# A change to a kernel

A Trainium2 kernel in raw Bass. Each change is traced through the code before it is run; then its result is given, and at the end why.

## The inputs

From the reference program:

~~~python
kernel_name = 'mk_xattn_seq_d4_seqx_r8_91b437'
~~~

The reference program's inputs, by name, type and shape:

~~~text
x: float32 [32, 64, 128]
ctx_1024: float32 [32, 64, 128]
mask_SxS2_ik0: int32 [64, 64]
mask_Bx1x1xS2_if1: int32 [32, 1, 1, 64]
mask_Bx1xSxS2_ff0: float32 [32, 1, 64, 64]
L0_xattn_Wq: float32 [128, 128]
L0_xattn_bq: float32 [128]
L0_xattn_Wk: float32 [128, 128]
L0_xattn_bk: float32 [128]
L0_xattn_Wv: float32 [128, 128]
L0_xattn_bv: float32 [128]
L0_xattn_Wo: float32 [128, 128]
L0_xattn_bo: float32 [128]
L0_xattn_ln_gamma: float32 [128]
L0_xattn_ln_beta: float32 [128]
L1_xattn_self_wq: float32 [128, 128]
L1_xattn_self_bq: float32 [128]
L1_xattn_self_wk: float32 [128, 128]
L1_xattn_self_bk: float32 [128]
L1_xattn_self_wv: float32 [128, 128]
L1_xattn_self_bv: float32 [128]
L1_xattn_self_wo: float32 [128, 128]
L1_xattn_self_bo: float32 [128]
L1_xattn_cross_wq: float32 [128, 128]
L1_xattn_cross_bq: float32 [128]
L1_xattn_cross_wk: float32 [128, 128]
L1_xattn_cross_bk: float32 [128]
L1_xattn_cross_wv: float32 [128, 128]
L1_xattn_cross_bv: float32 [128]
L1_xattn_cross_wo: float32 [128, 128]
L1_xattn_cross_bo: float32 [128]
L1_xattn_ff_w1: float32 [128, 512]
L1_xattn_ff_b1: float32 [512]
L1_xattn_ff_w2: float32 [512, 128]
L1_xattn_ff_b2: float32 [128]
L1_xattn_n1_g: float32 [128]
L1_xattn_n1_b: float32 [128]
L1_xattn_n2_g: float32 [128]
L1_xattn_n2_b: float32 [128]
L1_xattn_n3_g: float32 [128]
L1_xattn_n3_b: float32 [128]
L2_xattn_Wt: float32 [128, 128]
L2_xattn_bt: float32 [128]
L2_xattn_Wv: float32 [128, 128]
L2_xattn_bv: float32 [128]
L2_xattn_Wg: float32 [128, 256]
L2_xattn_bg: float32 [128]
L2_xattn_gamma: float32 [128]
L2_xattn_beta: float32 [128]
L3_xattn_ln1_w: float32 [128]
L3_xattn_ln2_w: float32 [128]
L3_xattn_Wq: float32 [128, 1024]
L3_xattn_Wk: float32 [128, 256]
L3_xattn_Wv: float32 [128, 256]
L3_xattn_Wo: float32 [1024, 128]
L3_xattn_Wgate: float32 [128, 512]
L3_xattn_Wup: float32 [128, 512]
L3_xattn_Wdown: float32 [512, 128]
~~~

## The kernel

This version passes the check below. Parts that the changes do not touch are left out, as marked.

~~~python
from contextlib import ExitStack
import numpy as np
import concourse.bass as bass
from concourse import mybir
F32 = mybir.dt.float32
BF16 = mybir.dt.bfloat16
I32 = mybir.dt.int32
ALU = mybir.AluOpType
ACT = mybir.ActivationFunctionType
AX = mybir.AxisListType
B, S, D = 32, 64, 128
H, DH = 16, 8
GB = 4
GT = GB * S
NG = B // GB
# ... lines 16 to 20 left out
FT = FF // 128
NKV, HD3 = 4, 64
NQ3 = H // 2
MASKED = -float(2 ** 60)
LN_EPS, RMS_EPS, Q_EPS = 1e-5, 1e-6, 1e-5
RMS_SCALE = D ** -0.5
SC8 = float(DH) ** -0.5
CV = {n: i for i, n in enumerate(
    ["g0", "b0"] + [f"{k}{p}" for p in range(NPH) for k in ("bq", "bk")] + [f"b1_{i}" for i in range(FT)]
    + ["bt", "bvis", "bg", "ln1", "ln2"] + [f"hm{c}" for c in range(4)])}
RV = {n: i for i, n in enumerate(["bo0", "bo1", "bo2", "b2", "g1", "be1", "g2", "be2", "g3", "be3", "g4", "be4", "bv0", "bv1", "bv2"])}
BV = RV["bv0"]
C_ID, C_E2, C_SA, C_SB, C_S2, C_ROPEQ, C_COS, C_SIN, C_END = 0, 128, 256, 384, 512, 640, 768, 832, 896
NSEL = 5
NK3 = NKV * HD3
RG = 4
VIS = 8
WARM = 10
S_BANK, PT_BANK, A_BANK, N_BANK, SUM_BANK = (0, 1, 2, 3), (4, 5), 6, 7, 5
# ... lines 40 to 45 stand in the diff
    c[p, C_ID + p] = 1.0
    for col in range(128):
        c[p % S == col % S, C_E2 + col] = 1.0
        c[p % 32 == col % S, C_SA + col] = 1.0
        c[p % 32 == col % S - 32, C_SB + col] = 1.0
        c[p % 32 == col // S, C_S2 + col] = 1.0
    inv = (np.float32(1.0) / np.float32(10000.0) ** (np.arange(0, HD3, 2, dtype=np.float32) / np.float32(HD3)))
    ang = np.arange(S, dtype=np.float32)[:, None] * inv[None, :].astype(np.float32)
    ang = np.concatenate([ang, ang], -1)
    cos, sin = np.cos(ang).T.astype(np.float32), np.sin(ang).T.astype(np.float32)
    sin = np.concatenate([-sin[:HD3 // 2], sin[HD3 // 2:]], 0)
    c[:, C_ROPEQ:C_ROPEQ + 2 * S] = np.tile(np.concatenate([cos, -sin], 1), (2, 1)) * np.float32(HD3 ** -0.5)
    c[:, C_COS:C_COS + HD3] = np.concatenate([cos.T, cos.T], 0)
    c[:, C_SIN:C_SIN + HD3] = np.concatenate([sin.T, sin.T], 0)
    return c
def build(nc, dr, out):
    with ExitStack() as ctx:
# ... lines 63 to 69 left out
        k3 = wide[:, 4096:7168].rearrange("p (g c a k) -> p g c a k", g=KEPT, c=2, a=2)
# ... lines 71 to 82 left out
        q3 = [[t.rearrange("p (c m q) -> p c m q", c=2, m=4) for t in half]
              for half in ((wide[:, 0:2048], ctx_tok[:, :, :].rearrange("p n d -> p (n d)")),
                           (blocks[:, 1024:3072], q3x[:, :]))]
        kcs = sb("kcs", [128, TG, NK3])
# ... lines 87 to 98 left out
        wv3 = sb("wv3", [128, NKV * HD3])
# ... lines 100 to 166 left out
        kc = sb("kc", [128, TG, NK3])
        ks = wa[:, :, :, :].rearrange("p a b c -> p (a b c)")[:, FT * GT:FT * GT + TG * NK3]\
# ... lines 169 to 179 left out
        rsm = sb("rsm", [128, 2, TG])
        ps = ctx.enter_context(nc.psum_tensor("ps", [128, 8, 512], F32))
        ident = cst[:, C_ID:C_ID + 128]
        N, QSUM = ps[:, N_BANK, :], ps[:, SUM_BANK, :]
        def a_bank(w):
            return ps[:, N_BANK if w == 1 else A_BANK, :]
        def col(name):
            i = CV[name]
            return cv[:, i:i + 1]
        head_masks = cv[:, CV["hm0"]:CV["hm0"] + 4]
        def row(name, n=TG):
            return rv[:, RV[name], :].unsqueeze(1).to_broadcast([128, n, D])
        names = """ld_x0 ld_x1 ld_x ld_small ld_cst ld_bv ld_rv ld_w0 ld_wa ld_ctx0 ld_ctx ld_w ld_m ld_w3 cst_bf quant q_sum q_abs q_gam q_gc ones_set eps_set pz
            ln0_mv ln0_ve ln0_nm ln0_c ln0_s ln0_r ln0 mc_set m_bias
            pe_in act_in pe_qk act_q act_k pool_k act_rk pe_v dve_v pe_s dve_max pe_sm act_exp pe_pt act_pt pe_pv dve_ot
            dve_rc dve_atok dve_at pe_o pool_res dve_y dve_st dve_mv dve_ve pool_r pool_yn pool_yg pool_x
# ... lines 196 to 209 stand in the diff
            (("s0", 0), ("s1", 0), ("l_in", 2), ("s0", 1), ("s1", 1), ("in", 1), ("k", 2), ("v", 2), ("l_text", 2),
             ("t0", 0), ("q0", 1), ("q1", 1), ("t1", 0), ("l_gate", 2)),
# ... lines 212 to 218 stand in the diff
        LAST = (("s0", 0), ("s1", 0), ("m_in", -1), ("pv0", -1), ("pv1", -1), ("mg0", -1), ("mu0", -1), ("out", -1),
                ("mg1", -1), ("t0", 0), ("t1", 0), ("mu1", -1))
# ... lines 221 to 227 stand in the diff
        RAMP = (("q0", 0), ("q1", 0), ("q2", 0), ("q3", 0))
        PER_UNIT = {"s0": "s3a", "s1": "s3a", "t0": "t3e", "t1": "t3e", "pv0": "pv3e", "pv1": "pv3e"}
        UNITS = (*PER_UNIT, "out", "n_in", "ng", "nu", "nd")
        BY_ACT = ("in", "l_in", "l_text", "l_gate", "l_back", "k", "kt", "ks", "v", "m_in", "n_in")
        def half(r, h):
            steps = LAST if (r, h) == (NG - 1, 1) else (OPENING if r == 0 else SECOND if r == 1 else HALVES)[h]
            uses = [(what, 2 * r + h + d if what in UNITS else r + d) for what, d in steps]
            return [(what, i) for what, i in uses if 0 <= i < (2 * NG if what in UNITS else NG)]
        order = [*EARLY, *RAMP, *(use for r in ROUNDS for h in range(2) for use in half(r, h)), *CLOSING]
        NEARLY = len(EARLY)
        slot = {use: n for n, use in enumerate(order)}
        def filled(what, g):
            return sum(w not in PER_UNIT for w, _ in order[:slot[what, g] + 1])
        def ring_bank(n):
            return (4, 7)[n % 2] if n < NEARLY else RING3[(n - NEARLY) % len(RING3)]
# ... lines 243 to 246 left out
        def released(what, i):
            if what in PER_UNIT:
                return sm[PER_UNIT[what]], 2 * i + int(what[-1]) + 1
            mine = what in BY_ACT
            return (sm["a_use" if mine else "d_use"],
                    sum(w not in PER_UNIT and (w in BY_ACT) == mine for w, _ in order[:slot[what, i] + 1]))
# ... lines 253 to 259 left out
        def _(eng):
            x_v = dr["x_tok"].rearrange("(n p) d -> p n d", p=128)
            wa_v = wa[:, :, :, :].rearrange("p a b c -> p (a b c)")
            eng.dma_start(wa_v[:, 0:4 * 128], dr["wa"][:, 0:4 * 128]).then_inc(sm["ld_w0"], 16)
            eng.dma_start(x_all[:, 0:TG, :], x_v[:, 0:TG, :]).then_inc(sm["ld_x0"], 16)
            eng.dma_start(ctx_t[:, 0:2 * GT], dr["ctx_t"][:, 0:2 * GT]).then_inc(sm["ld_ctx0"], 16)
            eng.dma_start(x_all[:, TG:2 * TG, :], x_v[:, TG:2 * TG, :]).then_inc(sm["ld_x1"], 16)
            eng.dma_start(rv[:, BV:, :].rearrange("p a b -> p (a b)"), dr["rv"][:, BV * D:].partition_broadcast(128))\
               .then_inc(sm["ld_bv"], 16)
            eng.dma_start(x_all[:, 2 * TG:NT, :], x_v[:, 2 * TG:NT, :]).then_inc(sm["ld_x"], 16)
            eng.dma_start(ctx_t[:, 2 * GT:], dr["ctx_t"][:, 2 * GT:]).then_inc(sm["ld_ctx"], 16)
            eng.dma_start(rv[:, 0:BV, :].rearrange("p a b -> p (a b)"), dr["rv"][:, 0:BV * D].partition_broadcast(128))\
               .then_inc(sm["ld_rv"], 16)
            eng.dma_start(wa_v[:, 4 * 128:], dr["wa"][:, 4 * 128:]).then_inc(sm["ld_wa"], 16)
            eng.dma_start(cst[:, 128:], dr["cst"][:, 128:]).then_inc(sm["ld_cst"], 16)
            eng.wait_ge(sm["mc_set"], 1)
            for r in range(RG):
                eng.dma_start(mself[32 * r:32 * r + 32, :, :], dr["mask_self"].rearrange("(s r) k -> r s k", s=2))\
                   .then_inc(sm["ld_m"], 16)
                eng.dma_start(mcross[32 * r:32 * r + 2, :, :], dr["mask_cross"].rearrange("(n b) k -> b n k", b=2))\
                   .then_inc(sm["ld_m"], 16)
            eng.dma_start(w1[:, :], dr["w1"]).then_inc(sm["ld_w"], 16)
            eng.dma_start(w2[:, :, :], dr["w2"].rearrange("(t p) n -> p t n", p=128)).then_inc(sm["ld_w"], 16)
            eng.dma_start(wl2[:, :, :].rearrange("p a b -> p (a b)"), dr["wl2"]).then_inc(sm["ld_w"], 16)
            m3_src = dr["mask_l3"].rearrange("b q k -> q b k")
            for half in range(2):
                eng.dma_start(m3[half * S:(half + 1) * S, :, :], m3_src).then_inc(sm["ld_w3"], 16)
            eng.dma_start(ctx_tok[:, :, :], dr["ctx_tok"].rearrange("(n p) d -> p n d", p=128)).then_inc(sm["ld_w3"], 16)
            for t, n in ((wq3[:, :, :].rearrange("p a b -> p (a b)"), "wq3"),
                         (wk3[:, :], "wk3"),
                         (wv3[:, :], "wv3"), (wo3[:, :, :].rearrange("p a b -> p (a b)"), "wo3"),
                         (wg3[:, :, :].rearrange("p a b -> p (a b)"), "wg3"),
# ... lines 292 to 301 stand in the diff
            eng.wait_ge(sm["st_out"], 16 * (NG + 1))
        LD_W3 = 16 * 9
        LD_M = 16 * 2 * RG
        @block.tensor
        def _(pe):
            mm = nc.tensor.matmul
            pe.wait_ge(sm["ones_set"], 1)
            for i in range(WARM):
                if i == WARM - 4:
                    pe.wait_ge(sm["q_abs"], 1)
                    mm(QSUM[:, 0:4], ones[:, :], qs[:, :], start=True, stop=True).then_inc(sm["q_sum"], 1)
                mm(ps[:, S_BANK[i % 4], 0:128], ones[:, :], ones[:, :], start=True, stop=True)
            pe.wait_ge(sm["ld_small"], 32)
            def transposes_in(w):
                ph, g = divmod(w, NG)
                if ph == 0:
# ... lines 318 to 508 left out
            weigh_values(NW - 1)
            mlp_up(0)
            project_out(NW - 2)
            mlp_in(1)
            mlp_up(1)
            mlp_in(2)
            mlp_down(0)
            project_out(NW - 1)
            def part_in(what, g):
                if what == "in":
                    pe.wait_ge(sm["h_n"], g + 1)
                    src = [hn[:, g % 2, i, :] for i in range(TG)]
                elif what == "m_in":
                    pe.wait_ge(sm["m_n"], g + 1)
                    src = [hm[:, g % 2, i, :] for i in range(TG)]
                elif what in ("kt", "ks"):
# ... lines 525 to 531 stand in the diff
                    src = [x_all[:, TG * g + i, :] for i in range(TG)]
                else:
                    pe.wait_ge(sm["g_f"], g + 1)
                    src = [fus[:, g % 2, i * 128:i * 128 + 128] for i in range(TG)]
                bank = bank_of(what, g)
                for i, a in enumerate(src):
                    ins = nc.tensor.transpose(bank[:, i * 128:i * 128 + 128], a, ident)
                return ins
            def part_q(g, i):
                if i == 0:
                    pe.wait_ge(*released("in", g))
                for j in range(2):
                    ins = mm(bank_of(f"q{i}", g)[:, j * GT:j * GT + GT], wq3[:, 2 * i + j, :], hn_t[:, g % 2, :],
                             start=True, stop=True, skip_group_check=True)
                return ins
            def part_kv(what, g):
                pe.wait_ge(sm["w_ln"], 2)
# ... lines 549 to 553 left out
            def part_out(n):
                g, u = divmod(n, TG)
                pe.wait_ge(sm["pv3e"], 2 * (n + 1))
# ... lines 557 to 560 left out
            def part_text(g):
                pe.wait_ge(*released("l_in", g))
                return mm(bank_of("l_text", g)[:, 0:GT], wl2[:, 0, :], xl_t[:, g % 2, :], start=True, stop=True)
            def part_gate(g):
                pe.wait_ge(*released("l_text", g))
# ... lines 566 to 571 left out
            def part_gate_up(g, j, i):
                if (j, i) == (0, 0):
                    pe.wait_ge(*released("m_in", g))
# ... lines 575 to 582 left out
            def token_gate_up(what, n):
                pe.wait_ge(*released("n_in", n))
# ... lines 585 to 588 left out
            def token_down(n):
                pe.wait_ge(*released("nu", n))
# ... lines 591 to 594 left out
            def part_down(g):
                pe.wait_ge(*released("mu1", g))
# ... lines 597 to 601 left out
            def take_bank(what, i):
                n = slot[what, i]
                bank = ring_bank(n)
                if before(n) is not None:
                    pe.wait_ge(*released(*order[before(n)]))
# ... lines 607 to 618 left out
            def fill(what, g):
                take_bank(what, g)
                if what in ("in", "m_in", "kt", "ks", "l_in", "l_back"):
# ... lines 622 to 628 left out
                elif what == "l_text":
# ... lines 630 to 634 left out
                elif what == "n_in":
                    ins = token_in(g)
                elif what == "nd":
                    ins = token_down(g)
                elif what in ("ng", "nu"):
                    ins = token_gate_up(what, g)
                else:
                    ins = part_gate_up(g, "gu".index(what[1]), int(what[2]))
                ins.then_inc(sm["p_use"], 1)
            def scores3(n):
                g, u = divmod(n, TG)
                gs = g % 2
                banks = [bank_of("s0", n), bank_of("s1", n)]
                for j in range(2):
                    take_bank(f"s{j}", n)
                toks = [slice((2 * u + b) * S, (2 * u + b) * S + S) for b in range(2)]
# ... lines 651 to 657 stand in the diff
                        for i in range(2):
                            for b in range(2):
                                cols = slice(((2 * a + i) * 2 + b) * S, ((2 * a + i) * 2 + b) * S + S)
                                for h in range(2):
                                    for j in range(2):
                                        rows = slice(j * S, j * S + S)
                                        ins = mm(banks[j][h * S:h * S + S, cols], q3[gs][a][rows, c, 2 * i + h, toks[b]],
                                                 k3[rows, g % KEPT, c, a, toks[b]],
                                                 start=(a, c, i, b) == (0, 0, 0, 0), stop=True, skip_group_check=True)
                ins.then_inc(sm["s3"], 1)
            def transpose3(t):
                take_bank(f"t{t % 2}", t // 2)
                pe.wait_ge(sm["s3n"], t + 1)
                bank = bank_of(f"t{t % 2}", t // 2)
                for c in range(4):
                    ins = nc.tensor.transpose(bank[:, c * 128:c * 128 + 128], probs[:, t % 2, c * 128:c * 128 + 128], ident)
                ins.then_inc(sm["t3"], 1)
            def values3(n):
                g, u = divmod(n, TG)
                take_bank("pv0", n)
                take_bank("pv1", n)
                pe.wait_ge(sm["t3e"], 2 * n + 2)
                if u == 0:
                    pe.wait_ge(*released("v", g))
                for a in range(2):
                    for j in range(2):
                        for b in range(2):
                            rows = slice(b * S, b * S + S)
                            ins = mm(bank_of(f"pv{b}", n)[j * S:j * S + S, a * 256:a * 256 + 256],
                                     v3[g % KEPT][rows, u, (2 * a + j) * HD3:(2 * a + j) * HD3 + HD3],
                                     probs_t[rows, j, a * 256:a * 256 + 256], start=True, stop=True, skip_group_check=True)
                ins.then_inc(sm["pv3"], 1)
            def use_bank(what, i):
                if what == "s0":
                    scores3(i)
                elif what == "pv0":
# ... lines 694 to 698 left out
            for g in range(2, NG):
                mlp_up(g)
                for use in EARLY_A.get(g, ()):
# ... lines 702 to 710 left out
            for r in ROUNDS:
                for h in range(2):
                    for use in half(r, h):
# ... lines 714 to 717 left out
        def _(act):
# ... lines 719 to 796 left out
            def scale_weights():
                act.wait_ge(sm["ld_w3"], LD_W3)
                for wt in (wk3, wv3):
                    A_(wt[:, :], wt[:, :], ACT.Copy, scale=col("ln1")).then_inc(sm["w_ln"], 1)
            def context_squares(n):
                if n >= 2:
                    act.wait_ge(sm["c_sq"], n - 1)
                A_(sq[:, n % 2, :], ctx_tok[:, n, :], ACT.Square, accum_out=ssc[:, n:n + 1]).then_inc(sm["c_sq"], 1)
# ... lines 805 to 838 left out
            def l2_exp(g):
                gs = g % 2
                act.wait_ge(sm["g_max2"], g + 1)
                act.wait_ge(*released("l_gate", g))
# ... lines 843 to 854 left out
            def sq3(g):
                if g == 0:
                    act.wait_ge(sm["c_sq"], NT)
                if g >= 2:
                    act.wait_ge(sm["h_n"], g - 1)
                act.wait_ge(sm["g_x"], g + 1)
                for i in range(TG):
                    if g >= 1:
                        act.wait_ge(sm["h_sq"], TG * (g - 1) + i + 1)
                    A_(sq[:, i, :], x_all[:, TG * g + i, :], ACT.Square, scale=RMS_SCALE, accum_out=ss3[:, g % 2, i, 0:1]).then_inc(sm["h_sq"], 1)
            def m_sq(g):
                act.wait_ge(*released("out", TG * g + 1))
# ... lines 867 to 873 left out
            def token_square(n):
                act.wait_ge(*released("out", n))
# ... lines 876 to 879 left out
            def token_rms(n):
                gs, i = (NG - 1) % 2, n % 2
                act.wait_ge(sm["m_r"], n - NG + 2)
                act.wait_ge(sm["p_use"], filled("m_in", NG - 3))
                A_(hm[:, gs, i, :], x_all[:, n, :], ACT.Copy, scale=rsm[:, gs, i:i + 1]).then_inc(sm["m_n"], 1)
            def token_tanh(n):
                act.wait_ge(sm["p_use"], filled("ng", n))
                A_(th[n % 2], bank_of("ng", n), ACT.Tanh, scale=0.5).then_inc(sm["m_th"], 1)
            def rms(g):
                gs = g % 2
                act.wait_ge(sm["h_r"], g + 1)
                if g >= 2:
                    act.wait_ge(sm["p_use"], filled("in", g - 2))
                for i in range(TG):
                    ins = A_(hn[:, gs, i, :], x_all[:, TG * g + i, :], ACT.Copy, scale=rs3[:, gs, i:i + 1])
                ins.then_inc(sm["h_n"], 1)
            def m_rms(g):
                act.wait_ge(sm["m_r"], g + 1)
                if g >= 2:
                    act.wait_ge(sm["p_use"], filled("m_in", g - 2))
# ... lines 900 to 902 left out
            def read(what, g):
                bank = bank_of(what, g)
                gs = g % 2
                act.wait_ge(sm["p_use"], filled(what, g))
                if what == "in":
                    ins = A_(hn_t[:, gs, :], bank[:, 0:GT], ACT.Copy, scale=col("ln1"))
                elif what == "m_in":
                    ins = A_(hm_t[:, gs, :], bank[:, 0:GT], ACT.Copy, scale=col("ln2"))
                elif what == "n_in":
                    ins = A_(hm_t[:, (NG - 1) % 2, g % 2 * 128:g % 2 * 128 + 128], bank[:, 0:128], ACT.Copy, scale=col("ln2"))
                elif what == "l_in":
                    if g >= 2:
                        act.wait_ge(sm["g_f"], g - 1)
                    ins = A_(xl_t[:, gs, :], bank[:, 0:GT], ACT.Copy)
                elif what == "l_text":
                    ins = A_(tp_t[:, gs, :], bank[:, 0:GT], ACT.Identity, bias=col("bt"))
                elif what == "l_gate":
                    if g >= 2:
                        act.wait_ge(sm["g_gp"], g - 1)
                    ins = A_(agp[:, gs, :], bank, ACT.Copy)
                elif what == "l_back":
                    if g >= 2:
                        act.wait_ge(sm["g_yn"], g - 1)
                    ins = A_(fused[:, gs, :], bank[:, 0:GT], ACT.Copy)
                elif what in ("kt", "ks"):
                    if g >= KEPT:
                        act.wait_ge(sm["s3"], TG * (g - KEPT + 1))
                    ins = A_(k3[:, g % KEPT, ("kt", "ks").index(what), :, :].rearrange("p a k -> p (a k)"), bank, ACT.Copy)
                else:
                    act.wait_ge(sm["c_r"], 1)
                    if what == "k" and g >= 1:
                        act.wait_ge(sm["d_kc"], g)
                    if what == "v" and g >= KEPT:
                        act.wait_ge(sm["pv3"], TG * (g - KEPT + 1))
                    dst = kk if what == "k" else v3[g % KEPT]
                    for t in range(TG):
                        n = TG * g + t
                        ins = A_(dst[:, t, :], bank[:, t * NK3:t * NK3 + NK3], ACT.Copy, scale=rsc[:, n:n + 1])
                ins.then_inc(sm["a_use"], 1)
            def m_tanh(g, i):
                act.wait_ge(sm["p_use"], filled(f"mg{i}", g))
                A_(th[i], bank_of(f"mg{i}", g), ACT.Tanh, scale=0.5).then_inc(sm["m_th"], 1)
            def exps3(t):
                act.wait_ge(sm["s3x"], t + 1)
                A_(p3[:, t % 3, :], p3[:, t % 3, :], ACT.Exp).then_inc(sm["s3e"], 1)
            def evac_t3(t):
                act.wait_ge(sm["t3"], t + 1)
                if t >= 2:
                    act.wait_ge(sm["pv3"], t // 2)
                A_(probs_t[:, t % 2, :], bank_of(f"t{t % 2}", t // 2), ACT.Copy).then_inc(sm["t3e"], 1)
            def evac_pv3(t):
                g, u = divmod(t, GB)
                act.wait_ge(sm["pv3"], t // 2 + 1)
                if g >= 2 and u == 0:
                    act.wait_ge(sm["p_use"], filled("out", TG * (g - 2) + 1))
                A_(a3_t[:, g % 2, :, u * S:u * S + S], bank_of(f"pv{t % 2}", t // 2).rearrange("p (a q) -> p a q", q=S), ACT.Copy)\
                    .then_inc(sm["pv3e"], 1)
            def opening():
                A_(first_exp[:, :], neghalf[:, 0:1], ACT.Exp)
                sq3(1)
                read("l_in", 2)
# ... lines 964 to 970 left out
                read("l_text", 2)
                exps3(2)
                exps3(3)
                evac_t3(1)
                read("l_gate", 2)
                l2_exp(2)
                evac_pv3(0)
                evac_pv3(1)
                read("kt", 1)
                read("ks", 1)
                evac_t3(2)
                l2_tanh(2)
            def joining():
                evac_t3(3)
                read("l_back", 2)
                evac_pv3(2)
# ... lines 987 to 996 stand in the diff
                m_sq(0)
                read("l_gate", 3)
                evac_t3(4)
                read("in", 2)
                l2_exp(3)
                evac_t3(5)
                m_rms(0)
            def first_half(r):
                n = 2 * r
                live, older = r < NG, 0 <= n - 1 < 2 * NG
                if older:
                    evac_t3(2 * n - 1)
                if r < NG - 1:
                    sq3(r + 1)
                if older:
                    evac_pv3(2 * n - 2)
                    evac_pv3(2 * n - 1)
                if r + 2 < NG:
                    read("l_in", r + 2)
# ... lines 1016 to 1020 left out
                if r + 2 < NG:
                    read("l_text", r + 2)
# ... lines 1023 to 1035 left out
                if 0 <= r - 1 < NG:
                    m_rms(r - 1)
            def second_half(r):
                n = 2 * r + 1
                live = r < NG
                if live:
                    evac_pv3(2 * n - 2)
                    evac_pv3(2 * n - 1)
                if 0 <= r - 1 < NG:
                    read("m_in", r - 1)
                if r + 2 < NG:
                    l2_tanh(r + 2)
                if live:
                    exps3(2 * n)
                if r + 2 < NG:
                    read("kt", r + 2)
# ... lines 1052 to 1058 stand in the diff
                if r + 2 < NG:
                    read("l_back", r + 2)
                evac_t3(2 * n)
                if 0 <= r - 1 < NG:
                    m_tanh(r - 1, 1)
            def closing():
                n = NT - 1
                read("m_in", NG - 2)
                evac_pv3(2 * n - 2)
                evac_pv3(2 * n - 1)
                exps3(2 * n)
                exps3(2 * n + 1)
                m_tanh(NG - 2, 0)
                m_tanh(NG - 2, 1)
                token_square(n - 1)
                evac_t3(2 * n)
# ... lines 1075 to 1081 left out
                token_rms(n)
                read("n_in", n)
                token_tanh(n)
            gelu(2)
            f_in(3)
            read("k", 0)
            read("l_in", 0)
            gelu(3)
            read("v", 0)
            read("l_text", 0)
            f_in(4)
            read("l_gate", 0)
            read("l_in", 1)
            gelu(4)
            read("l_text", 1)
            f_in(5)
# ... lines 1098 to 1104 stand in the diff
            gelu(5)
            read("k", 1)
            read("l_back", 0)
            f_in(7)
            l2_tanh(1)
            gelu(6)
            read("v", 1)
            read("l_back", 1)
            sq3(0)
            rms(0)
            read("in", 0)
            gelu(7)
            opening()
            joining()
            second_half(1)
            for r in ROUNDS[2:-1]:
# ... lines 1121 to 1125 left out
        def _(dve):
# ... lines 1127 to 1134 left out
            V.tensor_reduce(qs[:, :], wa[:, 0, :, :], AX.X, ALU.add, apply_absolute_value=True).then_inc(sm["q_abs"], 1)
            def ln0(g):
# ... lines 1137 to 1145 left out
                V.tensor_reduce(veps[:, g % 2, :], mv[:, g % 2, :, 1:3], AX.X, ALU.add).then_inc(sm["ln0_ve"], 1)
                if g < 2:
                    V.tensor_reduce(nmean[:, g, :], mv[:, g, :, 0:1], AX.X, ALU.add, negate=True).then_inc(sm["ln0_nm"], 1)
            def scales():
                dve.wait_ge(sm["q_sum"], 1)
                for n, (scale, add) in enumerate(((1.0, 0.0), (0.5, 0.5 * Q_EPS), (-0.5, -0.5 * Q_EPS))):
                    V.tensor_scalar(qg[:, n, :], QSUM[:, 0:4], scale / (D * D), add, ALU.mult, ALU.add).then_inc(sm["q_gam"], 1)
                dve.wait_ge(sm["q_gam"], 3)
            def quantise(i):
# ... lines 1155 to 1163 left out
                V.tensor_tensor(w, w, pos, ALU.add).then_inc(sm["quant"], 1)
# ... lines 1165 to 1174 left out
            def visual_sums(i):
# ... lines 1176 to 1179 left out
                V.tensor_reduce(vpool[:, b], ctx_t[:, :].rearrange("p (b k) -> p b k", k=S)[:, b, :], AX.X, ALU.add)\
                    .then_inc(sm["v_sum"], 1)
            def evac_v(w):
# ... lines 1183 to 1188 left out
                for j in range(2):
                    for b2 in range(2):
# ... lines 1191 to 1194 left out
                        ins = V.tensor_tensor(dst.rearrange("p (t m) d -> p t m d", t=TG), src,
                                              bias.unsqueeze(1).to_broadcast([S, TG, NP, DH]), ALU.add)
# ... lines 1197 to 1225 left out
            def layer_norm(src, n, s, gs, st=st, mv=mv, veps=veps):
# ... lines 1227 to 1232 left out
                V.tensor_reduce(veps[:, gs, :], mv[:, gs, :, 1:3], AX.X, ALU.add).then_inc(sm[s + "ve"], 1)
            def residual(w):
# ... lines 1235 to 1239 left out
                if ph == 0:
                    V.tensor_tensor(x_all[:, TG * g:TG * g + TG, :], src, resb[:, ws, :, :], ALU.add)\
# ... lines 1242 to 1246 left out
                V.tensor_tensor(y[:, ws, :, :], src, resb[:, ws, :, :], ALU.add).then_inc(sm["dve_y"], 1)
# ... lines 1248 to 1250 left out
            def pass_rows(w):
# ... lines 1252 to 1261 left out
                for t in range(TG):
                    V.scalar_tensor_tensor(x_all[:, TG * g + t, :], yg[:, gs, t, :], rstd[:, gs, t:t + 1],
                                           rv[:, RV[f"be{ph}"], :], ALU.mult, ALU.add).then_inc(sm[("pool_yg", "pool_x")[t]], 1)
            def ffn_sum(g):
# ... lines 1266 to 1272 left out
                V.tensor_tensor(y[:, gs, :, :], ps[:, DOWN_BANK, 0:GT].rearrange("p (t d) -> p t d", d=D),
                                resb[:, gs, :, :], ALU.add).then_inc(sm["f_y"], 1)
                dve.wait_ge(sm["f_y"], g + 1)
                layer_norm(lambda t: y[:, gs, t, :], g, "f_", gs)
            def ffn_rows(g):
# ... lines 1278 to 1284 left out
                for t in range(TG):
                    ins = V.scalar_tensor_tensor(x_all[:, TG * g + t, :], yg[:, gs, t, :], rstd[:, gs, t:t + 1],
                                                 rv[:, RV["be3"], :], ALU.mult, ALU.add)
                ins.then_inc(sm["f_x"], 1)
            def context_mean():
                dve.wait_ge(sm["c_sq"], NT)
                V.tensor_scalar(msc[:, :], ssc[:, :], 1.0 / D, RMS_EPS, ALU.mult, ALU.add).then_inc(sm["c_ms"], 1)
# ... lines 1292 to 1335 left out
            def l2_max(g):
                gs = g % 2
                dve.wait_ge(*released("l_gate", g))
# ... lines 1339 to 1341 left out
                V.tensor_reduce(agm2[:, gs, :], agm[:, gs, :].unsqueeze(2).to_broadcast([128, GB, 2]), AX.X, ALU.add, negate=True).then_inc(sm["g_max2"], 1)
# ... lines 1343 to 1352 left out
            def l2_weigh(g):
                gs = g % 2
                dve.wait_ge(sm["g_sig"], g + 1)
                V.scalar_tensor_tensor(wvis[:, gs, :], gate[:, gs, :], 1.0, ex[:, gs, :, :].rearrange("p b k -> p (b k)"),
                                       ALU.add, ALU.mult).then_inc(sm["g_w"], 1)
            def l2_stats(g):
                dve.wait_ge(*released("l_back", g))
# ... lines 1360 to 1369 left out
            def l2_rows(g):
# ... lines 1371 to 1377 left out
                for t in range(TG):
                    V.scalar_tensor_tensor(x_all[:, TG * g + t, :], yn2[:, gs, t, :], rstd2[:, gs, t:t + 1],
                                           rv[:, RV["be4"], :], ALU.mult, ALU.add).then_inc(sm[("g_yg", "g_x")[t]], 1)
            def rms_mean(g):
                dve.wait_ge(sm["h_sq"], TG * g + TG)
                V.tensor_reduce(ms3[:, g % 2, :], ss3[:, g % 2, :, :], AX.X, ALU.add)\
                    .then_inc(sm["h_ms"], 1)
            def m_rms_mean(g):
                dve.wait_ge(sm["m_sq"], TG * g + TG)
                V.tensor_reduce(msm[:, g % 2, :], ssm[:, g % 2, :, :], AX.X, ALU.add)\
                    .then_inc(sm["m_ms"], 1)
            def read_q(g, i):
                if g >= 2 and i == 0:
                    dve.wait_ge(sm["s3"], TG * (g - 1))
# ... lines 1392 to 1394 left out
                return V.tensor_tensor(q3[g % 2][i // 2][:, :, m:m + 2, :].rearrange("p c m (b q) -> p c (m b) q", q=S),
                                       bank_of(f"q{i}", g).rearrange("p (b q) -> p b q", q=S).unsqueeze(1)
                                       .to_broadcast([128, 2, 2 * GB, S]), tab, ALU.mult)
            def rotate_k(g):
                dve.wait_ge(*released("k", g))
                if g >= 1:
                    dve.wait_ge(sm["d_kr"], g)
                    dve.wait_ge(sm["p_use"], filled("kt", g - 1))
                half = HD3 // 2
                k = kk[:, :, :].rearrange("p t (n d) -> p (t n) d", d=HD3)
                kcv = kc[:, :, :].rearrange("p t (n d) -> p (t n) d", d=HD3)
                ksv = ks[:, :, :].rearrange("p t (n d) -> p (t n) d", d=HD3)
                n = TG * NKV
                V.tensor_tensor(kcv, k, cst[:, C_COS:C_COS + HD3].unsqueeze(1).to_broadcast([128, n, HD3]), ALU.mult)
                for j in range(2):
                    tab = cst[:, C_SIN + j * half:C_SIN + j * half + half].unsqueeze(1).to_broadcast([128, n, half])
                    ins = V.tensor_tensor(ksv[:, :, j * half:j * half + half], k[:, :, (1 - j) * half:(2 - j) * half], tab,
                                          ALU.mult)
                ins.then_inc(sm["d_kc"], 1)
            def token_mean(n):
                gs, i = (NG - 1) % 2, n % 2
                dve.wait_ge(sm["m_sq"], n + 1)
                V.tensor_reduce(msm[:, gs, i:i + 1], ssm[:, gs, i:i + 1, :], AX.X, ALU.add).then_inc(sm["m_ms"], 1)
            def token_read_gate(n):
                dve.wait_ge(sm["m_th"], n + 1)
                return V.scalar_tensor_tensor(th[n % 2], th[n % 2], 1.0, bank_of("ng", n), ALU.add, ALU.mult)
            def token_read_up(n):
                dve.wait_ge(*released("ng", n))
# ... lines 1423 to 1425 left out
            def token_read_x(n):
                return V.tensor_tensor(x_all[:, n, :], bank_of("nd", n)[:, 0:128], x_all[:, n, :], ALU.add)
            def read_out(n):
                return V.tensor_tensor(x_all[:, n, :], bank_of("out", n)[:, 0:128], x_all[:, n, :], ALU.add)
            def read_x(what, g):
                xs = x_all[:, TG * g:TG * g + TG, :]
                return V.tensor_tensor(xs, bank_of(what, g)[:, 0:GT].rearrange("p (t d) -> p t d", d=D), xs, ALU.add)
            def read_gate(g, i):
                dve.wait_ge(sm["m_th"], 2 * g + i + 1)
                return V.scalar_tensor_tensor(th[i], th[i], 1.0, bank_of(f"mg{i}", g), ALU.add, ALU.mult)
            def read_up(g, i):
                dve.wait_ge(*released(f"mg{i}", g))
                return V.scalar_tensor_tensor(h3[:, 2 * i:2 * i + 2, :].rearrange("p n q -> p (n q)"), th[i], 0.5,
                                              bank_of(f"mu{i}", g), ALU.mult, ALU.mult)
            def read(what, g):
                dve.wait_ge(sm["p_use"], filled(what, g))
                if what[0] == "q":
                    ins = read_q(g, int(what[1]))
                elif what == "out":
                    ins = read_out(g)
                elif what == "md":
                    ins = read_x(what, g)
                elif what == "ng":
                    ins = token_read_gate(g)
                elif what == "nu":
                    ins = token_read_up(g)
                elif what == "nd":
                    ins = token_read_x(g)
                elif what[1] == "g":
                    ins = read_gate(g, int(what[2]))
                else:
                    ins = read_up(g, int(what[2]))
                ins.then_inc(sm["d_use"], 1)
            def smax3(t):
                dve.wait_ge(sm["s3"], t // 2 + 1)
                if t >= 3:
                    dve.wait_ge(sm["s3n"], t - 2)
# ... lines 1463 to 1466 left out
                V.tensor_tensor(slot3.rearrange("p (i n) -> p i n", i=4), bank_of(f"s{t % 2}", t // 2).rearrange("p (i n) -> p i n", i=4),
                                mask, ALU.add).then_inc(sm["s3a"], 1)
                dve.wait_ge(sm["s3a"], t + 1)
                V.tensor_reduce(mx3[:, t % 3, :], slot3.rearrange("p (a k) -> p a k", k=S), AX.X, ALU.max).then_inc(sm["s3m"], 1)
            def sum3(t):
                dve.wait_ge(sm["s3e"], t + 1)
                V.tensor_reduce(sm3[:, t % 3, :], p3[:, t % 3, :].rearrange("p (a k) -> p a k", k=S), AX.X, ALU.add)\
                    .then_inc(sm["s3s"], 1)
                dve.wait_ge(sm["s3s"], t + 1)
                V.reciprocal(rc3[:, t % 3, :], sm3[:, t % 3, :]).then_inc(sm["s3r"], 1)
            def opening():
# ... lines 1478 to 1490 left out
                read("q2", 1)
                read("q3", 1)
# ... lines 1493 to 1536 left out
            def second_half(r):
# ... lines 1538 to 1549 left out
                if r + 1 < NG:
                    read("q2", r + 1)
                if live:
                    sum3(2 * n + 1)
                if r + 1 < NG:
                    read("q3", r + 1)
# ... lines 1556 to 1625 left out
        def _(pool):
            P = nc.gpsimd
            def rsqrt(dst, src, n, done):
                P.tensor_tensor(dst, src, neghalf[:, 0:n], ALU.pow).then_inc(done, 1)
            P.memset(neghalf[:, :], -0.5).then_inc(sm["pz"], 1)
            P.memset(v_bd[:, :, :, :], 0.0).then_inc(sm["pz"], 1)
            pool.wait_ge(sm["pz"], 2)
            for j in range(2):
                P.memset(v_bd[j * S:j * S + S, :, :, 16 + j:17 + j], 1.0).then_inc(sm["pz"], 1)
                pool.wait_ge(sm["pz"], 3 + j)
            def ln0_r(g):
# ... lines 1637 to 1641 left out
                for t in range(TG):
                    ins = P.tensor_scalar(xn_all[:, TG * g + t, :], x_all[:, TG * g + t, :], mv[:, g % 2, t, 0:1],
                                          rstd[:, g % 2, t:t + 1], ALU.subtract, ALU.mult)
                ins.then_inc(sm["ln0"], 1)
            def biased_residual(w):
# ... lines 1647 to 1657 left out
                P.tensor_tensor(resb[:, w % 2, :, :], x_all[:, TG * g:TG * g + TG, :], row(f"bo{ph}"), ALU.add)\
                    .then_inc(sm["pool_res"], 1)
            def affine(ve, r, yn_s, yg_s, x_s, n, g, gs, gamma, beta):
# ... lines 1661 to 1663 left out
                for t in range(TG):
                    ins = P.tensor_scalar(yg[:, gs, t, :], y[:, gs, t, :], mv[:, gs, t, 0:1], rstd[:, gs, t:t + 1],
# ... lines 1666 to 1668 left out
            def scale_shift(done_yn, yg_s, x_s, n, g, gs, gamma, beta, yn, yg):
                pool.wait_ge(done_yn, n + 1)
                P.tensor_tensor(yg[:, gs, :, :], yn[:, gs, :, :], row(gamma), ALU.mult).then_inc(yg_s, 1)
                pool.wait_ge(yg_s, n + 1)
                P.tensor_tensor(x_all[:, TG * g:TG * g + TG, :], yg[:, gs, :, :], row(beta), ALU.add).then_inc(x_s, 1)
            def mask_k(w):
# ... lines 1675 to 1678 left out
                P.tensor_tensor(r_op[:, w % 2, c:, :], k_t[:, w % 2, :].unsqueeze(1).to_broadcast([128, 4 - c, GT]),
# ... lines 1680 to 1691 left out
            def f_res(g):
# ... lines 1693 to 1697 left out
                P.tensor_tensor(resb[:, g % 2, :, :], x_all[:, TG * g:TG * g + TG, :], row("b2"), ALU.add)\
                    .then_inc(sm["f_res"], 1)
            for w in range(NW):
                if w == NW - 2:
                    pool.wait_ge(sm["c_ms"], 1)
                    rsqrt(rsc[:, :], msc[:, :], NT, sm["c_r"])
# ... lines 1704 to 1716 left out
                rsqrt(rstd[:, w % 2, :], veps[:, w % 2, :], TG, sm["pool_r"])
                f_res(w - (NW - 2))
            pass_rstd(NW - 2)
            def subtract3(t):
                pool.wait_ge(sm["s3m"], t + 1)
                rows = p3[:, t % 3, :].rearrange("p (a k) -> p a k", k=S)
                P.tensor_tensor(rows, rows, mx3[:, t % 3, :].unsqueeze(2).to_broadcast([128, NP, S]), ALU.subtract)\
                    .then_inc(sm["s3x"], 1)
            def probs3(t):
                pool.wait_ge(sm["s3r"], t + 1)
                if t >= 2:
                    pool.wait_ge(sm["t3"], t - 1)
                P.tensor_tensor(probs[:, t % 2, :].rearrange("p (a k) -> p a k", k=S),
                                p3[:, t % 3, :].rearrange("p (a k) -> p a k", k=S),
                                rc3[:, t % 3, :].unsqueeze(2).to_broadcast([128, NP, S]), ALU.mult)\
                    .then_inc(sm["s3n"], 1)
# ... lines 1733 to 1746 stand in the diff
                pool.wait_ge(sm["g_sc"], g + 1)
                if g >= 2:
                    pool.wait_ge(sm["g_sig"], g - 1)
                cells = gp[:, gs, :].rearrange("p (b k) -> p b k", k=S)
                P.tensor_tensor(cells, ex[:, gs, :, :], gvr[:, gs, :].unsqueeze(2).to_broadcast([128, GB, S]), ALU.mult)\
                    .then_inc(sm["g_gm"], 1)
                pool.wait_ge(sm["g_gm"], g + 1)
                P.tensor_tensor(gp[:, gs, :], gp[:, gs, :], agp[:, gs, 0:GT], ALU.add).then_inc(sm["g_gp"], 1)
            def l2_fuse(g):
                gs = g % 2
                pool.wait_ge(sm["g_w"], g + 1)
                if g >= 2:
                    pool.wait_ge(sm["p_use"], filled("l_back", g - 2))
                P.tensor_tensor(fus[:, gs, :].rearrange("p (b k) -> p b k", k=S),
                                wvis[:, gs, :].rearrange("p (b k) -> p b k", k=S),
                                vpr[:, gs, :].unsqueeze(2).to_broadcast([128, GB, S]), ALU.mult).then_inc(sm["g_fm"], 1)
                pool.wait_ge(sm["g_fm"], g + 1)
                P.tensor_tensor(fus[:, gs, :], fus[:, gs, :], xl_t[:, gs, :], ALU.add).then_inc(sm["g_f"], 1)
# ... lines 1765 to 1769 left out
            def rms_power(g):
                pool.wait_ge(sm["h_ms"], g + 1)
                rsqrt(rs3[:, g % 2, :], ms3[:, g % 2, :], TG, sm["h_r"])
# ... lines 1773 to 1869 left out
def kernel(**inputs):
# ... lines 1871 to 1874 left out
    def pairs(a):
        return a.reshape(D, 2, 2, 4, HD3).transpose(0, 1, 3, 2, 4).reshape(D, NQ3, 2 * HD3)
# ... lines 1877 to 1915 left out
~~~

## The check

Each version is built for the chip and then run in the instruction-level simulator with its race detector on. The run must end, and the outputs must be finite and agree with the reference within bounds. A version can fail by a data race, a semaphore race, a deadlock, NaN or inf, wrong values, a read of memory that it has not written, or a refusal by the build. The simulator fills memory that was never written with NaN and refuses most reads of bytes that still belong to an earlier tile.

## Change 1, to the kernel above

~~~diff
--- before.py
+++ after.py
@@ -40,6 +40,7 @@
 UP_BANK, FIN_BANK, DOWN_BANK = ((1, 2), (3, 0)), 6, 5
 RING3 = (7, 4, 1, 2, 3, 0, 6, 5)
 KEPT = 3
+TURNED_ON_PE = 1
 def constants():
     c = np.zeros((128, C_END), np.float32)
     p = np.arange(128)
@@ -196,14 +197,14 @@
             f_in f_ine f_h f_g f_o f_y f_st f_mv f_ve f_r f_yn f_x f_res
             v_sum v_mean v_pe v_evac v_half g_max g_max2 g_exp g_er g_sc g_gm g_gp g_sig g_w g_fm g_f
             g_st g_mv g_ve g_r g_yn g_yg g_x
-            h_sq h_ms h_r h_n p_use d_use a_use c_sq c_ms c_r w_ln d_kc d_kr d_ks s3 s3a s3m s3x s3e s3s s3r s3n t3 t3e pv3 pv3e
+            h_sq h_ms h_r h_n p_use d_use a_use c_sq c_ms c_r w_ln d_kc d_kr d_ks k_swap s3 s3a s3m s3x s3e s3s s3r s3n t3 t3e pv3 pv3e
             m_sq m_ms m_r m_n m_th st_out""".split()
         sm = {n: sem(n) for n in names}
         block = ctx.enter_context(nc.Block())
         HALVES = (
             (("s0", 0), ("s1", 0), ("pv0", -1), ("pv1", -1), ("l_in", 2), ("md", -2), ("l_text", 2), ("k", 2), ("out", -1),
              ("in", 1), ("l_gate", 2), ("t0", 0), ("t1", 0), ("q0", 1), ("q1", 1)),
-            (("s0", 0), ("s1", 0), ("pv0", -1), ("pv1", -1), ("m_in", -1), ("kt", 2), ("ks", 2), ("q2", 1), ("q3", 1),
+            (("s0", 0), ("s1", 0), ("pv0", -1), ("pv1", -1), ("m_in", -1), ("kt", 2), ("q2", 1), ("q3", 1),
              ("out", -1), ("v", 2), ("mg0", -1), ("mu0", -1), ("l_back", 2), ("t0", 0), ("mg1", -1), ("mu1", -1), ("t1", 0)),
         )
         OPENING = (
@@ -212,7 +213,7 @@
             (("q2", 1), ("q3", 1), ("pv0", -1), ("pv1", -1), ("kt", 1), ("ks", 1), ("t0", 0), ("out", -1), ("t1", 0)),
         )
         SECOND = (
-            (("s0", 0), ("s1", 0), ("l_back", 1), ("pv0", -1), ("pv1", -1), ("l_in", 2), ("k", 2), ("kt", 1), ("ks", 1),
+            (("s0", 0), ("s1", 0), ("l_back", 1), ("pv0", -1), ("pv1", -1), ("l_in", 2), ("kt", 1), ("k", 2),
              ("l_text", 2), ("out", -1), ("l_gate", 2), ("t0", 0), ("in", 1), ("t1", 0), ("q0", 1), ("q1", 1)),
             HALVES[1],
         )
@@ -221,7 +222,7 @@
         CLOSING = (("n_in", NT - 2), ("pv0", NT - 1), ("pv1", NT - 1), ("md", NG - 2), ("out", NT - 1), ("ng", NT - 2),
                    ("nu", NT - 2), ("n_in", NT - 1), ("ng", NT - 1), ("nu", NT - 1), ("nd", NT - 2), ("nd", NT - 1))
         ROUNDS = range(NG)
-        EARLY_A = {2: (("k", 0),), 3: (("v", 0), ("l_text", 0)), 4: (("l_text", 1),), 5: (("kt", 0), ("ks", 0)),
+        EARLY_A = {2: (("k", 0),), 3: (("v", 0), ("l_text", 0)), 4: (("l_text", 1),), 5: (("kt", 0),),
                    6: (("k", 1), ("l_back", 0)), 7: (("l_back", 1),)}
         EARLY_B = {2: (("l_in", 0),), 3: (("l_gate", 0), ("l_in", 1)), 4: (("l_gate", 1),), 6: (("v", 1),), 7: (("in", 0),)}
         EARLY = [use for g in range(NG + 1) for part in (EARLY_A, EARLY_B) for use in part.get(g, ())]
@@ -292,10 +293,22 @@
                          (wd3[:, :, :].rearrange("p a b -> p (a b)"), "wd3")):
                 eng.dma_start(t, dr[n]).then_inc(sm["ld_w3"], 16)
             o_v = out.rearrange("(n p) d -> p n d", p=128)
+            def swap_halves(g):
+                half = HD3 // 2
+                eng.wait_ge(*released("kt", g))
+                for i in range(4):
+                    to, of = half * i, half * (i ^ 1)
+                    eng.dma_start(k3[to:to + half, g % KEPT, 1, :, :], k3[of:of + half, g % KEPT, 0, :, :])\
+                       .then_inc(sm["k_swap"], 16)
+            swap_halves(0)
+            swap_halves(2)
+            swap_halves(3)
             for g in range(NG - 1):
                 eng.wait_ge(*released("md", g))
                 eng.dma_start(o_v[:, TG * g:TG * g + TG, :], x_all[:, TG * g:TG * g + TG, :])\
                    .then_inc(sm["st_out"], 16)
+                if g + 4 < NG:
+                    swap_halves(g + 4)
             for n in range(NT - 2, NT):
                 eng.wait_ge(*released("nd", n))
                 eng.dma_start(o_v[:, n, :], x_all[:, n, :]).then_inc(sm["st_out"], 16)
@@ -525,7 +538,7 @@
                     if what == "kt":
                         pe.wait_ge(sm["d_kr"], g + 1)
                     else:
-                        pe.wait_ge(sm["d_ks"], 2 * g + 2)
+                        pe.wait_ge(sm["d_ks"], 2)
                     src = [(kc if what == "kt" else kcs)[:, i, a * 128:a * 128 + 128] for a in range(2) for i in range(TG)]
                 elif what == "l_in":
                     pe.wait_ge(sm["f_x"], g + 1)
@@ -651,7 +664,10 @@
                 for a in range(2):
                     if u == 0 and a == 0:
                         pe.wait_ge(*released("q1", g))
-                        pe.wait_ge(*released("ks", g))
+                        if g == TURNED_ON_PE:
+                            pe.wait_ge(*released("ks", g))
+                        else:
+                            pe.wait_ge(sm["k_swap"], 64 * (g if g > TURNED_ON_PE else g + 1))
                     if u == 0 and a == 1:
                         pe.wait_ge(*released("q3", g))
                     for c in range(2):
@@ -987,10 +1003,9 @@
                 evac_pv3(3)
                 exps3(4)
                 read("l_in", 3)
-                read("k", 3)
                 read("kt", 2)
                 exps3(5)
-                read("ks", 2)
+                read("k", 3)
                 read("l_text", 3)
                 sq3(2)
                 rms(2)
@@ -1052,7 +1067,6 @@
                 if live:
                     exps3(2 * n + 1)
                 if r + 2 < NG:
-                    read("ks", r + 2)
                     read("v", r + 2)
                 if 0 <= r - 1 < NG:
                     m_tanh(r - 1, 0)
@@ -1098,7 +1112,6 @@
             l2_exp(0)
             read("l_gate", 1)
             read("kt", 0)
-            read("ks", 0)
             f_in(6)
             l2_exp(1)
             l2_tanh(0)
@@ -1733,14 +1746,15 @@
             def sum_k(g):
                 pool.wait_ge(sm["d_kc"], g + 1)
                 if g >= 1:
-                    pool.wait_ge(sm["p_use"], filled("ks", g - 1))
+                    pool.wait_ge(sm["p_use"], filled("ks" if g - 1 == TURNED_ON_PE else "kt", g - 1))
                 half = HD3 // 2
                 def swapped(a, j):
                     return a.rearrange("p t (n d) -> p (t n) d", d=HD3)[:, :, (1 - j) * half:(2 - j) * half]
-                for j in range(2):
-                    P.tensor_tensor(kcs.rearrange("p t (n d) -> p (t n) d", d=HD3)[:, :, j * half:j * half + half],
-                                    swapped(kc[:, :, :], j), swapped(ks, j), ALU.add).then_inc(sm["d_ks"], 1)
-                pool.wait_ge(sm["d_ks"], 2 * g + 2)
+                if g == TURNED_ON_PE:
+                    for j in range(2):
+                        P.tensor_tensor(kcs.rearrange("p t (n d) -> p (t n) d", d=HD3)[:, :, j * half:j * half + half],
+                                        swapped(kc[:, :, :], j), swapped(ks, j), ALU.add).then_inc(sm["d_ks"], 1)
+                    pool.wait_ge(sm["d_ks"], 2)
                 P.tensor_tensor(kc[:, :, :], kc[:, :, :], ks[:, :, :], ALU.add).then_inc(sm["d_kr"], 1)
             def l2_logits(g):
                 gs = g % 2
~~~

### Trace

**Step 1, hunks in order.**
1. New constant `TURNED_ON_PE = 1`.
2. New semaphore `k_swap`. `HALVES[1]` loses `("ks", 2)`.
3. `SECOND[0]` loses `("ks", 1)` and puts `kt` before `k`.
4. `EARLY_A[5]` loses `("ks", 0)`. The ring slots, banks and `p_use`/`a_use` counts shift.
5. The DMA queue gains `swap_halves`: four SBUF to SBUF copies within `k3`, from c=0 to c=1, each adding 16 to `k_swap`. It is called for 0, 2, 3, then 4..7 after the stores.
6. The PE transpose for `ks` waits for `d_ks` 2 instead of `2 * g + 2`.
7. `scores3` waits for `ks` only at g=1, and otherwise for `k_swap`.
8. ACT `joining`: `kt 2`, `exps3(5)`, `k 3`. `ks 2` goes.
9. ACT `second_half` loses `ks`.
10. The ACT early list loses `ks 0`.
11. Pool `sum_k`: the `kcs` sums run at g=1 only, and the wait on the earlier fill becomes `kt` except after g=1.

**Step 2, are the swapped values right?** The old `kcs` half j was `swapped(kc, j) + swapped(ks, j)`, which is the rotated key with the two 32-wide halves of each 64-wide head exchanged. Transposing 128 columns (two heads) puts element p on partition p, so the exchange is p to p^32. The copies go: i=0 to 0 of 32; i=1 to 32 of 0; i=2 to 64 of 96; i=3 to 96 of 64. The `k3` index is `[p, g, c, a, k]`, source c=0, destination c=1. The values match.

Is the operand legal? Partitions come from dim 0, 32 of them at 32-aligned starts, and both sides stay inside the row. The dtype is the same on both sides, so there is no cast. Legal.

**Step 3, the Pool, DVE and PE producer chain.** For g=0, Pool no longer writes `kcs`, and nobody fills `ks 0`. For g=1, `d_ks` goes 0 to 2, Pool waits for 2, then adds in place into `kc`. PE waits for 2 and reads `kcs`. That is the only pair of increments, so the constant 2 is exact. For g=2, Pool waits for `filled("ks", 1)`, which is in `order` through `OPENING[1]`. For g=3 it waits for `filled("kt", 2)`, a use that exists. `rotate_k(g)` waits for `d_kr` g and `filled("kt", g-1)` before rewriting `kc` and `ks`, and the Pool reads of both precede the `d_kr` increment or complete before it. Nothing is loose here.

**Step 4, ring and ACT order.** The early uses number 2+4+2+1+3+2 = 14. The last, `in 0`, has n=13 and bank 7. `q0 0` takes `RING3[0]` = 7, and PE waits for `released("in", 0)` for `part_q` anyway.
In round 1 the PE order is `l_in 3`, `kt 2`, `k 3`, `l_text 3`. ACT reads `l_in 3`, `kt 2`, `k 3`, `l_text 3`. The two agree. ACT's `k 3` waits for `d_kc` 3, given by `rotate_k(2)`, which needs `k 2` and `kt 1`, both from round 0. No cycle appears. The body of `before` is left out, so only its use in `take_bank` is seen.

**Step 5, does the DMA queue deadlock?** The order is swap 0, 2, 3, store `md 0`, swap 4, store `md 1`, swap 5, and so on to swap 7 after `md 3`. Swap 3 needs `kt 3` (round 1, half 1). Swap 4 needs `md 0` (round 2, half 0) and `kt 4` (round 2, half 1), and its consumer is round 4. Swap 7 needs `md 3` and `kt 7`, both round 5, and is consumed in round 7. No wait points backwards.

**Step 6, reuse of k3.** Swap g writes slot g%3, c=1, last read by the scores of g-3. ACT's `kt` evacuation waits for `s3 >= TG * (g - KEPT + 1)` before its `a_use`, and the DMA waits for that `a_use`. For g=3 that is `s3` 2, both score units of g=0. Write after read is closed. For g=4 the old contents are ACT's `ks 1`, ordered by the same chain. The opposite hazard, ACT overwriting c=0 while a swap still reads it, rests on `scores3(2g)` having really waited for the swap, so it depends on the next step.

**Step 7, which increments can meet the k_swap waits?** PE waits for `64 * (g if g > TURNED_ON_PE else g + 1)`: 64 at g=0, 128 at g=2, 192 at g=3, 448 at g=7. The seven swaps give 7*64 = 448, so the totals agree.

The question is whether a later swap can be in flight at an earlier threshold.
- g=0, threshold 64: swap 2 needs `kt 2`, which PE fills in round 1, after `scores3(0)` has passed the wait. Swap 2 cannot contribute. Sound.
- g=2, threshold 128: `scores3(4)` stands at the head of round 2. `SECOND[1]` is `HALVES[1]`, and in round 1 its `("kt", 2)` is `kt 3`, filled and read before round 2's scores. The DMA queue issues swap 2 after `kt 2`, then swap 3 after `released("kt", 3)`. Between them stands no wait on `k_swap`. So eight copies, worth 128 on top of swap 0's 64, can be outstanding when PE waits for 128.
- Middle, g=4, threshold 256: `kt 5` is filled in round 3, half 1, before `scores3(8)`. Swap 5 needs only `md 1` and `kt 5`, so it can overlap swap 4.
- g=7, threshold 448: this is the full total, so it is sound.

Does queue order save g=2? The Trainium skill's page on DMA says completion is not FIFO per issuing engine, and that with two DMAs in flight on one semaphore a cumulative wait can pass before the earlier one has landed. It asks for one semaphore per in-flight slot. A slow copy of swap 2 can therefore be replaced in the count by a copy of swap 3. PE would then read `k3[:, 2, 1]` with part unwritten by the swap.

Does any other edge prove that swap 2 landed before swap 3 is issued? `released("kt", 3)` depends on ACT, PE and Pool work, never on swap 2's increments of `k_swap`. The only printed waits on `k_swap` are PE's, and the one before that of g=2 is that of g=0, which PE passes before swap 2 is issued. Nothing orders it.

**Step 8, comparison with the kernel's other DMA counts.** `ld_w3` is waited for at `LD_W3` = 144, its total, and `st_out` at its total. The loads of `x_all` in one queue have separate names, `ld_x0`, `ld_x1` and `ld_x`. `k_swap` is a count used at partial values while later transfers may run.

**Step 9, weighing.** Values, banks, `d_ks`, the queue order and slot reuse through `s3` hold. The fault is the `k_swap` wait of 128 at g=2, first met in round 2 and repeated through g=6. In simulated time swap 2 probably lands well before swap 3 starts, so wrong values are unlikely. The ordering itself is missing, and a race detector that does not assume FIFO DMA completion should report a wait that different increments can meet. What could let it pass is a detector that treats one queue's DMAs as ordered. The forecast is a semaphore race on `k_swap`.

Verdict before the run: it fails with a semaphore race (chance of passing: 27 in 100).

### Result

The version failed with a semaphore race.

~~~text
SemaphoreRace: PE (I-3410) waits for semaphore $212 k_swap >= 128, which can be met by SP (I-89) (incremented it to 80), SP (I-90) (incremented it to 96), SP (I-91) (incremented it to 112), SP (I-92) (incremented it to 128) and also by SP (I-94) (incremented it to 144), SP (I-95) (incremented it to 160), SP (I-96) (incremented it to 176), SP (I-97) (incremented it to 192): on hardware the wait may pass after either.
~~~

## Trying a fix

Step 7 found this fault: the message's `k_swap` >= 128 on PE is `scores3` at g=2. SP I-89 to I-92 (80 to 128) are swap 2; SP I-94 to I-97 (144 to 192) are swap 3. Each `k3` slot needs its own semaphore.

~~~diff
--- before.py
+++ after.py
@@ -198,5 +198,5 @@
             v_sum v_mean v_pe v_evac v_half g_max g_max2 g_exp g_er g_sc g_gm g_gp g_sig g_w g_fm g_f
             g_st g_mv g_ve g_r g_yn g_yg g_x
-            h_sq h_ms h_r h_n p_use d_use a_use c_sq c_ms c_r w_ln d_kc d_kr d_ks k_swap s3 s3a s3m s3x s3e s3s s3r s3n t3 t3e pv3 pv3e
+            h_sq h_ms h_r h_n p_use d_use a_use c_sq c_ms c_r w_ln d_kc d_kr d_ks k_swap0 k_swap1 k_swap2 s3 s3a s3m s3x s3e s3s s3r s3n t3 t3e pv3 pv3e
             m_sq m_ms m_r m_n m_th st_out""".split()
         sm = {n: sem(n) for n in names}
@@ -300,5 +300,5 @@
                     to, of = half * i, half * (i ^ 1)
                     eng.dma_start(k3[to:to + half, g % KEPT, 1, :, :], k3[of:of + half, g % KEPT, 0, :, :])\
-                       .then_inc(sm["k_swap"], 16)
+                       .then_inc(sm[f"k_swap{g % KEPT}"], 16)
             swap_halves(0)
             swap_halves(2)
@@ -668,5 +668,5 @@
                             pe.wait_ge(*released("ks", g))
                         else:
-                            pe.wait_ge(sm["k_swap"], 64 * (g if g > TURNED_ON_PE else g + 1))
+                            pe.wait_ge(sm[f"k_swap{g % KEPT}"], 64 * (g // KEPT + (g % KEPT != TURNED_ON_PE)))
                     if u == 0 and a == 1:
                         pe.wait_ge(*released("q3", g))
~~~

Swap g+3 is issued after `released("kt", g + 3)`, whose evacuation waits for all scores of g, so it follows PE's wait for swap g. The slots reach 64, 128, 192 for g=0, 3, 6; 64, 128 for 4, 7; and 64, 128 for 2, 5. Two more semaphores after $212 should fit in 256. The main remaining risk is a hidden race of the copies with earlier users of `wide` in left-out lines. Chance of passing: 84 in 100.

The patched version passed the check.

The run confirms that one semaphore per `k3` slot satisfies the race detector with values intact; the patched version was not run on a chip. The patch cures the fault: swap g+3 is issued after PE's wait for swap g, while neighbouring swaps may still overlap. It costs two more semaphores. "Each `k3` slot needs its own semaphore" is too strong: it is one cure. The feared race on `wide` did not show.

## Why change 1 failed

The deciding rule is in the Trainium skill's DMA page: completion is not FIFO per issuing engine, and two DMAs in flight on one semaphore can fill each other's count. Before the change ACT wrote both halves of `k3`, and PE waited for `released("ks", g)`, a count that one engine raises in its own order. A chip could be harmed: the score matmuls could read bytes of `k3[:, g % KEPT, 1]` that swap g has not yet written (not run).

The trace in hindsight. The forecast made before the first run was right, and by the real cause. Step 7 decided it and holds: it worked through the thresholds 64, 128, 256 and 448, found no `k_swap` wait between swap 2 and swap 3, and named the 128 wait at g=2. The result settles the doubt in step 9 over a detector that might treat one queue's DMAs as ordered: for the increments of swap 2 and swap 3 on `k_swap` it does not. The patched version's pass agrees with steps 2 to 6 on values, legality, ring order, queue order and slot reuse as far as the simulator sees. The slot reuse of step 6 also orders swap g+3 after PE's wait for swap g. Step 4 rested partly on the left-out body of `before`, and step 9's remark that swap 2 probably lands first in simulated time was a guess.

To carry over. When a change puts successive groups of DMAs on one semaphore and a consumer waits for a partial total, check that each group is issued only after a wait for the full total of the groups before it, or after an edge from the consumer that has already passed its own wait.
